# A change to a kernel

A Trainium2 kernel in raw Bass. Each change is traced through the code before it is run; then its result is given, and at the end why.

## The inputs

From the reference program:

~~~python
kernel_name = 'mk_gnn_preln_d4_gnn_r8_40f407'
~~~

The reference program's inputs, by name, type and shape:

~~~text
x: float32 [12500, 128]
src: int32 [212500]
dst: int32 [212500]
edge_attr_16: float32 [212500, 16]
edge_attr_20: float32 [212500, 20]
edge_attr_32: float32 [212500, 32]
edge_weight: float32 [212500]
L0_gnn_W_in2f: float32 [128, 128]
L0_gnn_W_f1: float32 [128, 20]
L0_gnn_b_f1: float32 [128]
L0_gnn_W_f2: float32 [128, 128]
L0_gnn_b_f2: float32 [128]
L0_gnn_W_o1: float32 [128, 128]
L0_gnn_b_o1: float32 [128]
L0_gnn_W_o2: float32 [128, 128]
L0_gnn_b_o2: float32 [128]
L1_gnn_W1: float32 [288, 128]
L1_gnn_b1: float32 [128]
L1_gnn_W2: float32 [128, 128]
L1_gnn_b2: float32 [128]
L3_gnn_coeff: float32 [64]
L3_gnn_ki: int32 [64]
L3_gnn_kj: int32 [64]
L3_gnn_ko: int32 [64]
~~~

## The kernel

This version passes the check below. Parts that the changes do not touch are left out, as marked.

~~~python
from contextlib import ExitStack
import concourse.bass as bass
from concourse import mybir
F32 = mybir.dt.float32
BF16 = mybir.dt.bfloat16
F16 = mybir.dt.float16
I32 = mybir.dt.int32
I16 = mybir.dt.int16
ALU = mybir.AluOpType
ACT = mybir.ActivationFunctionType
AX = mybir.AxisListType
P = 128
F = 128
G = 4
SLOTS = 4
BODY = G * SLOTS
DEEP = 8
BANK = 512
NRBF, NEF, NSH, NPATH = 20, 32, 16, 64
C_RBF, C_ONE, C_WEIGHT, C_SH = 0, NRBF, NRBF + 1, NRBF + 2
# ... lines 21 to 25 left out
C_SLOC = C_DST + 1
ROW = C_SLOC + 2
CARRY = C_SLOC + 1 - C_EF
S_EF, S_DST, S_SLOC = F, F + NEF, F + NEF + 1
SROW = F + CARRY
FAR = float(1 << 22)
SMU = 2.5 * 0.99 * 2.0 ** 0.5
# ... lines 33 to 40 left out
def parts_of(tensor, *columns):
    flat, parts, at = tensor[:, :, :].rearrange("p w f -> p (w f)"), [], 0
# ... lines 43 to 46 left out
    return parts
def allocate(nc, ctx, m):
    def sb(name, shape, dt=F32):
        return ctx.enter_context(nc.sbuf_tensor(name, shape, dt))
    W = m.windows
# ... lines 52 to 59 stand in the diff
    m.row_in, m.moved = Moves(nc, ctx, "row_in", DEEP), Moves(nc, ctx, "moved", DEEP)
    m.x = sb("x_nodes", [P, W, F])
    m.table = sb("node_table", [P, W, F])
    m.acc = sb("segment_sums", [P, W, F + 1])
    T = m.edge_tiles
    keys, pre_dst, pre_src, windows, some_slots = parts_of(m.acc, 2 * T, T, T, 2 * T, T)
# ... lines 66 to 69 left out
    parts = parts_of(m.table, BODY * ROW, BODY * SROW, 2 * T, m.tiles, m.tiles, m.tiles // 2)
# ... lines 71 to 78 left out
    m.ident = sb("ident", [P, P])
    m.ident_bf = sb("ident_bf", [P, P], BF16)
    m.before_bf = sb("before_bf", [P, P], BF16)
    m.before = sb("before", [P, P])
    m.ones_bf = sb("ones_bf", [P, 1], BF16)
    m.ones = sb("ones", [P, 1])
# ... lines 85 to 91 stand in the diff
    m.w_f2 = sb("w_f2", [F, F])
    m.b_f2 = sb("b_f2", [P, F])
    m.w_o1 = sb("w_o1", [F, F])
    m.b_o1 = sb("b_o1", [F, 1])
    m.b_o1_gelu = sb("b_o1_gelu", [F, 1])
    m.b_o1_lin = sb("b_o1_lin", [F, 1])
# ... lines 98 to 112 left out
    m.h_rows = dram("h_rows", [W * P, F])
    m.g_rows = dram("g_rows", [W * P, NPATH])
def tiles_of(table, tiles, t, first, last):
    return table.rearrange("(p t) c -> p t c", t=tiles)[:, bass.ds(t, G), first:last]
def window_registers(nc, eng, tile_window, t, windows):
    _, got = nc.values_load_multi_w_load_instructions(
        tile_window[0:1, bass.ds(t, G)], engines=[eng.engine], min_val=0, max_val=windows - 1,
# ... lines 120 to 128 stand in the diff
        return q * self.per + (self.head + self.per - self.per * slots)
    def start(self, eng):
        eng.sem_inc(self.sem, self.first)
    def again(self, groups):
        self.head += self.per * groups + self.first
class Moves:
    def __init__(self, nc, ctx, name, slots):
        self.sems = [ctx.enter_context(nc.semaphore(f"{name}{k}")) for k in range(slots)]
        self.head = [0] * slots
    def use(self, slots, per):
        self.slots, self.per = slots, 16 * per
    def before(self, q, k):
        return (q - k) * (self.per // self.slots) + self.head[k]
    def after(self, q, k):
        return (q - k) * (self.per // self.slots) + (self.head[k] + self.per)
    def again(self, groups):
        assert groups % self.slots == 0
        for k in range(self.slots):
            self.head[k] += self.per * (groups // self.slots)
def wait_apart(m, eng, sem, value):
    eng.wait_ge(sem, value).then_inc(m.waits_apart[eng.engine], 1)
# ... lines 150 to 168 left out
        loaded, made, cast, dve = sem("c_loaded"), sem("c_made"), sem("c_cast"), sem("c_dve")
# ... lines 170 to 178 left out
        block = ctx.enter_context(nc.Block())
# ... lines 180 to 195 left out
        def _(sp):
            for to, of in loads:
                sp.dma_start(to, of).then_inc(loaded, 16)
            sp.wait_ge(loaded, 16 * len(loads))
# ... lines 200 to 236 left out
def count_windows(nc, m, src_keys, dst_keys):
    W, T, TP = m.windows, m.edge_tiles, m.tiles
    with ExitStack() as ctx:
# ... lines 240 to 242 left out
        onehot, counted, scan = Steps(nc, ctx, "k_onehot"), Steps(nc, ctx, "k_counted", 1), sem("k_scan")
        based, tabled, blank_made = sem("k_based"), sem("k_tabled"), sem("k_blank_made")
        iotas, started_ready = sem("k_iotas"), sem("k_started_ready")
        halved, placed = sem("k_halved"), sem("k_placed")
        shifted, tile_iota, tile_iota_f, started = m.shifted, m.tile_iota, m.tile_iota_f, m.started
        oh = ctx.enter_context(nc.sbuf_tensor("count_onehot", [P, 2, 2, G, W], BF16))
# ... lines 249 to 254 left out
        banks = -(-max(T, TP) // BANK)
        pres = (m.pre_dst, m.pre_src)
        tile_windows = (m.tile_window_dst, m.tile_window_src)
        counts = [ctx.enter_context(nc.psum_tensor(f"counts{k}", [P, banks * BANK], F32)) for k in range(2)]
# ... lines 259 to 271 left out
            def _(pool):
                pool.memset(blank_d[:, :, :], 0.0)
                pool.memset(blank_s[:, :, :], 0.0)
                pool.iota(tile_iota[:, :], pattern=[[1, TP]], base=0, channel_multiplier=0).then_inc(iotas, 1)
                pool.wait_ge(iotas, 1)
                pool.memset(blank_d[:, :, C_DLOC:C_DLOC + 1], -1.0)
                pool.memset(blank_d[:, :, C_SLOC:C_SLOC + 1], -1.0)
                pool.memset(blank_d[:, :, C_POS:C_POS + 1].bitcast(I32), int(FAR)).then_inc(blank_made, 1)
                pool.memset(blank_s[:, :, S_SLOC:S_SLOC + 1], -1.0).then_inc(blank_made, 1)
# ... lines 281 to 325 left out
            def _(pe):
                pe.matmul(counts[0][0:W, 0:2], m.before[0:W, 0:W], n_f[:, :], start=True, stop=True).then_inc(based, 1)
                for k in range(2):
                    pe.wait_ge(started_ready, k + 1)
                    for c in range(0, TP, BANK):
                        n = min(BANK, TP - c)
                        last = pe.matmul(counts[1 - k][0:1, c:c + n], m.ones_bf[0:W, 0:1], started[:, c:c + n],
                                         start=True, stop=True)
                    last.then_inc(tabled, 1)
# ... lines 335 to 362 left out
def order_edges(nc, m, edges):
    W, T, TP = m.windows, m.edge_tiles, m.tiles
    with ExitStack() as ctx:
        def sb(name, shape, dt=F32):
            return ctx.enter_context(nc.sbuf_tensor(name, shape, dt))
        def bank(name, shape, dt=F32):
            return ctx.enter_context(nc.psum_tensor(name, shape, dt))
        rows = sb("o_rows", [P, SLOTS, G, ROW])
# ... lines 371 to 377 left out
        lo = sb("o_lo", [P, 2, G], I32)
        hi = sb("o_hi", [P, 2, G], I32)
        row = sb("o_row", [P, 2, G])
        none = sb("o_none", [P, G])
# ... lines 382 to 407 stand in the diff
            def make_onehot(q, k):
                v.wait_ge(turned.sem, turned.before_reuse(q, 2))
                v.wait_ge(multiplied.sem, multiplied.before_reuse(q, 2))
                v.tensor_tensor(
                    oh[:, k % 2, :, :, :],
                    m.key_windows[:, :, bass.ds(q * G, G)].unsqueeze(3).to_broadcast([P, 2, G, W]),
                    m.iota_windows[:, :].unsqueeze(1).unsqueeze(1).to_broadcast([P, 2, G, W]),
                    ALU.is_equal).then_inc(onehot.sem, 1)
            def multiply(q, k):
# ... lines 417 to 419 left out
                for key in range(2):
                    last = v.tensor_tensor(prod[:, key, :, :],
# ... lines 422 to 430 left out
            def add_rank(q, k):
                v.wait_ge(slotted.sem, slotted.before_reuse(q, 2))
                v.wait_ge(ranked.sem, ranked.after(q))
                v.wait_ge(looked.sem, looked.after(q))
# ... lines 435 to 447 stand in the diff
                v.tensor_copy(rows[:, k, :, C_DST], keys[:, 0, :])
# ... lines 449 to 455 stand in the diff
            def make_row(q, k):
                v.wait_ge(placed.sem, placed.before_reuse(q, 1))
                v.wait_ge(halved.sem, halved.after(q))
                v.scalar_tensor_tensor(row[:, :, :], lo[:, :, :], float(TP), hi[:, :, :], ALU.mult,
                                       ALU.add).then_inc(rowed.sem, 1)
            def place(q, k):
                v.wait_ge(rowed.sem, rowed.after(q))
                v.tensor_copy(rows[:, k, :, C_POS].bitcast(I32), row[:, 1, :])
                v.tensor_tensor(index[:, k, :], row[:, 0, :], none[:, :], ALU.add).then_inc(placed.sem, 1)
            multiplied.start(v)
            ranked.start(v)
# ... lines 467 to 472 stand in the diff
        def _(pe):
            def rank_and_turn(q, k):
                b = k % 2
                pe.wait_ge(multiplied.sem, multiplied.before_reuse(q, 2))
                pe.wait_ge(onehot.sem, onehot.after(q))
# ... lines 478 to 481 left out
                for key in range(2):
                    for j in range(G):
                        c = (key * G + j) * P
                        last = pe.transpose(oh_t_ps[0:W, c:c + P], oh[:, b, key, j, :], m.ident_bf[:, :])
# ... lines 486 to 501 left out
        def _(act):
            def copy(q, k):
                act.wait_ge(looked.sem, looked.before_reuse(q, 2))
                act.wait_ge(turned.sem, turned.after(q))
                act.activation(oh_t[:, k % 2, :], oh_t_ps[0:W, :], ACT.Copy).then_inc(copied.sem, 1)
            copied.start(act)
            in_step(act, T // G, SLOTS, (1, copy))
        @block.gpsimd
        def _(pool):
            def send(q, k):
                pool.wait_ge(m.blanks_d, m.blanks)
                wait_apart(m, pool, placed.sem, placed.after(q))
# ... lines 514 to 596 stand in the diff
                    last = v.tensor_tensor(window, prod_ps[b][:, 0:kept], bias, ALU.add)
# ... lines 598 to 719 stand in the diff
        def sb(name, shape, dt=F32):
            return ctx.enter_context(nc.sbuf_tensor(name, shape, dt))
        def bank(name):
            return ctx.enter_context(nc.psum_tensor(name, [P, BANK], F32))
        rows = sb("a_rows", [P, DEEP, G, ROW])
        index = sb("a_index", [P, SLOTS, G], I32)
        GP = G * P
        out, oh, oh_t, rbf_t, gelu, smu, own, filt = parts_of(
# ... lines 728 to 731 left out
        gelu, smu = (a.rearrange("p (b e) -> p b e", b=2) for a in (gelu, smu))
        oh_t = oh_t.rearrange("p (s e) -> p s e", s=SLOTS)
        rbf_t = rbf_t[0:NRBF + 1, :].rearrange("p (b e) -> p b e", b=2)
        oh_t_ps = ctx.enter_context(nc.psum_tensor("a_onehot_t_ps", [P, BANK], BF16))
        rbf_t_ps = bank("a_rbf_t_ps")
        hid_ps = [bank(f"a_hidden{b}") for b in range(2)]
        own_ps = [bank(f"a_own_ps{b}") for b in range(2)]
        filt_ps = [bank(f"a_filt_ps{b}") for b in range(2)]
# ... lines 740 to 755 stand in the diff
            def load(q, k):
                sp.wait_ge(scaled.sem, scaled.before_reuse(q, DEEP))
                wait_apart(m, sp, made.sem, made.before_reuse(q, DEEP))
                sp.dma_start(rows[:, k, :, :], tiles_of(m.by_dst, TP, q * G, 0, ROW)).then_inc(row_in.sems[k], 16)
            in_step(sp, N, DEEP, (0, load))
        @block.vector
        def _(v):
            def bias(q, k):
# ... lines 764 to 767 left out
            def make_onehot(q, k):
# ... lines 769 to 867 left out
def adding(nc, v, m, added, tile_window, totals_ps, columns):
    windows = [None] * G
    def add(j, q, k):
        acc = m.acc[:, bass.ds(windows[j], 1), 0:columns].rearrange("p w f -> p (w f)")
        v.wait_ge(added.sem, added.after(q) - added.per + j)
        v.tensor_tensor(acc, acc, totals_ps(k, j), ALU.add).then_inc(added.sem, 1)
    def add_first(summed):
        def stage(q, k):
            windows[:] = window_registers(nc, v, tile_window, q * G, m.windows)
            v.wait_ge(summed.sem, summed.after(q))
            add(0, q, k)
        return stage
    def add_next(j):
        return lambda q, k: add(j, q, k)
    return add_first, add_next
def layer0_sums(nc, m):
    TP, N = m.tiles, m.tiles // G
    with ExitStack() as ctx:
        rows = ctx.enter_context(nc.sbuf_tensor("b_rows_in", [P, SLOTS, G, SROW], F32))
        oh = ctx.enter_context(nc.sbuf_tensor("b_onehot", [P, SLOTS, G, P], F32))
        sum_ps = [ctx.enter_context(nc.psum_tensor(f"b_sum_ps{b}", [P, BANK], F32)) for b in range(SLOTS)]
# ... lines 889 to 896 stand in the diff
            def load(q, k):
                wait_apart(m, sp, summed.sem, summed.before_reuse(q, SLOTS))
                sp.dma_start(rows[:, k, :, :], tiles_of(m.by_src, TP, q * G, 0, SROW)).then_inc(row_in.sems[k], 16)
            in_step(sp, N, SLOTS, (0, load))
        @block.tensor
        def _(pe):
            def sums(q, k):
                pe.wait_ge(added.sem, added.before_reuse(q, SLOTS))
                pe.wait_ge(onehot.sem, onehot.after(q))
                for j in range(G):
                    last = pe.matmul(sum_ps[k][:, j * F:(j + 1) * F], oh[:, k, j, :], rows[:, k, j, 0:F],
# ... lines 908 to 924 left out
def layer1_edges(nc, m):
    W, TP, N = m.windows, m.tiles, m.tiles // G
    with ExitStack() as ctx:
        def sb(name, shape, dt=F32):
            return ctx.enter_context(nc.sbuf_tensor(name, shape, dt))
        def bank(name, n=1, dt=F32):
            return ctx.enter_context(nc.psum_tensor(name, [P, n * BANK], dt))
        rows = sb("c_rows", [P, DEEP, G, CARRY])
# ... lines 933 to 940 left out
        sum_ps = [bank(f"c_sum_ps{b}", 2) for b in range(2)]
        row_in, came = m.row_in, m.moved
        row_in.use(DEEP, 1)
        came.use(DEEP, G)
# ... lines 945 to 958 stand in the diff
            return sum_ps[k % 2][:, at:at + F + 1]
        @block.sync
        def _(sp):
            def load(q, k):
                wait_apart(m, sp, turned.sem, turned.before_reuse(q, DEEP))
                sp.dma_start(rows[:, k, :, :], tiles_of(m.by_src, TP, q * G, S_EF, SROW)).then_inc(row_in.sems[k], 16)
            in_step(sp, N, DEEP, (0, load))
# ... lines 966 to 977 left out
        def _(v):
            def make_index(q, k):
# ... lines 980 to 982 left out
            def make_onehot(q, k):
                v.wait_ge(turned.sem, turned.before_reuse(q, SLOTS))
                v.wait_ge(widened.sem, widened.before_reuse(q, SLOTS))
                v.tensor_tensor(oh_bf[:, k % SLOTS, :, :], rows[:, k, :, CARRY - 1:CARRY].to_broadcast([P, G, P]),
                                m.iota_nodes[:, :].unsqueeze(1).to_broadcast([P, G, P]),
                                ALU.is_equal).then_inc(onehot.sem, 1)
            def total_up(q, k):
                v.wait_ge(came.sems[k], came.after(q, k))
                v.wait_ge(owned.sem, owned.after(q))
                v.tensor_tensor(hid[:, k, :, 0:F], own_ps[k % 2][:, :].rearrange("p (g f) -> p g f", g=G),
                                hid[:, k, :, 0:F], ALU.add).then_inc(totalled.sem, 1)
# ... lines 994 to 1000 stand in the diff
            def own(q, k):
                b = k % 2
                windows = window_registers(nc, pe, m.tile_window_src, q * G, W)
                pe.wait_ge(totalled.sem, totalled.before_reuse(q, 2))
                pe.wait_ge(copied.sem, copied.after(q))
                for j in range(G):
                    to, of = own_ps[b][:, j * F:(j + 1) * F], slice(j * P, (j + 1) * P)
                    pe.matmul(to, oh_t[:, b, of], m.table[:, bass.ds(windows[j], 1), :].rearrange("p w f -> p (w f)"),
                              start=True, stop=False)
                    last = pe.matmul(to, ef_t[:, b, of], m.w1_ef[:, :], start=False, stop=True)
                last.then_inc(owned.sem, 1)
            def turn(q, k):
# ... lines 1013 to 1049 left out
def sums_by_dst(nc, m, layer, source, columns, weighted):
    W, TP, N = m.windows, m.tiles, m.tiles // G
    with ExitStack() as ctx:
        def sb(name, shape, dt=F32):
            return ctx.enter_context(nc.sbuf_tensor(name, shape, dt))
        def bank(name):
            return ctx.enter_context(nc.psum_tensor(name, [P, BANK], F32))
        rows = sb(f"d_rows_{layer}", [P, SLOTS, G, ROW])
# ... lines 1058 to 1060 left out
        sh_t_ps = [bank(f"d_sh_t_ps{b}_{layer}") for b in range(2)]
        path_ps = [bank(f"d_path_ps{b}_{layer}") for b in range(2)]
        sh_t = sb(f"d_sh_t_{layer}", [NSH, 2, G * P])
        value = sb(f"d_value_{layer}", [P, 2, G, columns])
        row_in = m.row_in
# ... lines 1066 to 1079 stand in the diff
        def _(sp):
            def load(q, k):
                wait_apart(m, sp, came.sems[k], came.before(q, k))
                if weighted:
                    sp.wait_ge(turned.sem, turned.before_reuse(q, SLOTS))
                wait_apart(m, sp, onehot.sem, onehot.before_reuse(q, SLOTS))
                sp.dma_start(rows[:, k, :, :], tiles_of(m.by_dst, TP, q * G, 0, ROW)).then_inc(row_in.sems[k], 16)
            in_step(sp, N, SLOTS, (0, load))
# ... lines 1088 to 1166 left out
        def _(act):
            def copy(q, k):
                act.wait_ge(pathed.sem, pathed.before_reuse(q, 2))
                act.wait_ge(turned.sem, turned.after(q))
                act.activation(sh_t[:, k % 2, :], sh_t_ps[k % 2][0:NSH, :], ACT.Copy).then_inc(copied.sem, 1)
            if weighted:
                copied.start(act)
                in_step(act, N, SLOTS, (1, copy))
# ... lines 1175 to 1196 stand in the diff
        stored = ctx.enter_context(nc.semaphore("stored"))
        block = ctx.enter_context(nc.Block())
        @block.sync
        def _(sp):
            sp.dma_start(out[0:full * P, :].rearrange("(w p) f -> p w f", p=P), m.x[:, 0:full, :]).then_inc(stored, 16)
            if rest:
                sp.dma_start(out[full * P:m.nodes, :], m.x[0:rest, full, :]).then_inc(stored, 16)
            sp.wait_ge(stored, 16 * (1 + (rest > 0)))
def program(nc, out, nodes, edge_count, src_keys, dst_keys, edges, **w):
    with ExitStack() as ctx:
        m = Memory()
        m.nodes, m.windows = nodes, -(-nodes // (2 * P)) * 2
        m.edge_tiles, m.tiles = edge_tiles(edge_count), ordered_tiles(edge_count, m.windows)
        allocate(nc, ctx, m)
# ... lines 1211 to 1230 stand in the diff
        store(nc, m, out)
def kernel(**inputs):
    import numpy as np
    import concourse.bacc as bacc
    from concourse.bass_utils import run_bass_kernel_spmd as run
    a = {k: np.ascontiguousarray(v) for k, v in inputs.items()}
    nodes, count = a["x"].shape[0], a["src"].shape[0]
    T, windows = edge_tiles(count), -(-nodes // (2 * P)) * 2
    x = np.zeros((windows * P, F), np.float32)
    x[:nodes] = a["x"]
    edges = np.zeros((P * T, ROW), np.float32)
# ... lines 1242 to 1264 left out
~~~

## The check

Each version is built for the chip and then run in the instruction-level simulator with its race detector on. The run must end, and the outputs must be finite and agree with the reference within bounds. A version can fail by a data race, a semaphore race, a deadlock, NaN or inf, wrong values, a read of memory that it has not written, or a refusal by the build. The simulator fills memory that was never written with NaN and refuses most reads of bytes that still belong to an earlier tile.

## Change 1, to the kernel above

~~~diff
--- before.py
+++ after.py
@@ -52,8 +52,8 @@
     m.blanks_d = ctx.enter_context(nc.semaphore("blanks_d"))
     m.blanks_s = ctx.enter_context(nc.semaphore("blanks_s"))
     m.norm_chain, m.norm_rooted = (ctx.enter_context(nc.semaphore(n)) for n in ("norm_chain", "norm_rooted"))
-    m.project_steps = [Steps(nc, ctx, f"p_{n}", head)
-                       for n, head in (("relued", 0), ("turned", 1), ("copied", 1), ("multiplied", 1), ("taken", 1))]
+    m.project_steps = [Steps(nc, ctx, f"p_{n}", before)
+                       for n, before in (("relued", 0), ("turned", 3), ("copied", 3), ("multiplied", 3), ("taken", 3))]
     m.waits_apart = {e.engine: ctx.enter_context(nc.semaphore(f"waits_apart_{n}"))
                      for n, e in (("sp", nc.sync), ("pool", nc.gpsimd), ("pe", nc.tensor))}
     m.blanks = 16 * (m.tiles // BODY)
@@ -85,7 +85,8 @@
     m.eps = sb("eps", [P, 1])
     m.tile_window_dst = sb("tile_window_dst", [1, m.tiles], I16)
     m.tile_window_src = sb("tile_window_src", [1, m.tiles], I16)
-    m.mean = sb("mean", [P, W])
+    m.stats = sb("stats", [P, W, 6])
+    m.mean, m.gap, m.std, m.shift = (sb(n, [P, W]) for n in ("mean", "gap", "std", "shift"))
     m.rstd = sb("rstd", [P, W])
     m.w_in2f = sb("w_in2f", [F, F])
     m.w_f1 = sb("w_f1", [NRBF + 1, F])
@@ -120,9 +121,9 @@
         skip_runtime_bounds_check_because="each entry is a count of 1 to `windows` bases, less one")
     return got
 class Steps:
-    def __init__(self, nc, ctx, name, head=0, per=1):
-        self.sem, self.first, self.per = ctx.enter_context(nc.semaphore(name)), head, per
-        self.head = head
+    def __init__(self, nc, ctx, name, before=0, per=1):
+        self.sem, self.per = ctx.enter_context(nc.semaphore(name)), per
+        self.head = self.first = (before + 1) * per if before else 0
     def after(self, q):
         return q * self.per + (self.head + self.per)
     def before_reuse(self, q, slots):
@@ -382,26 +383,27 @@
         rank_ps = [[bank(f"o_rank_ps{b}{k}", [P, BANK]) for k in range(2)] for b in range(2)]
         oh_t_ps = bank("o_onehot_t_ps", [P, 2 * BANK], BF16)
         look_ps = [bank(f"o_look_ps{b}", [P, BANK]) for b in range(2)]
-        row_in = [ctx.enter_context(nc.semaphore(f"o_row_in{k}")) for k in range(SLOTS)]
-        sent = [ctx.enter_context(nc.semaphore(f"o_sent{k}")) for k in range(SLOTS)]
+        row_in, sent = m.row_in, m.moved
+        row_in.use(SLOTS, 1)
+        sent.use(SLOTS, G)
         onehot = Steps(nc, ctx, "o_onehot_made")
-        turned = Steps(nc, ctx, "o_turned", head=1)
-        copied = Steps(nc, ctx, "o_copied", head=1)
-        looked = Steps(nc, ctx, "o_looked", head=1)
-        multiplied = Steps(nc, ctx, "o_multiplied", head=1)
-        ranked = Steps(nc, ctx, "o_ranked", head=1)
-        slotted = Steps(nc, ctx, "o_slotted", head=1)
-        summed = Steps(nc, ctx, "o_summed", head=1)
-        halved = Steps(nc, ctx, "o_halved")
-        rowed = Steps(nc, ctx, "o_rowed")
-        placed = Steps(nc, ctx, "o_placed", head=1)
+        turned = Steps(nc, ctx, "o_turned", before=1)
+        copied = Steps(nc, ctx, "o_copied", before=1)
+        looked = Steps(nc, ctx, "o_looked", before=1)
+        multiplied = Steps(nc, ctx, "o_multiplied", before=1)
+        ranked = Steps(nc, ctx, "o_ranked", before=1)
+        slotted = Steps(nc, ctx, "o_slotted", before=1)
+        summed = Steps(nc, ctx, "o_summed", before=1)
+        halved = Steps(nc, ctx, "o_halved", before=1)
+        rowed = Steps(nc, ctx, "o_rowed", before=1)
+        placed = Steps(nc, ctx, "o_placed", before=1)
         block = ctx.enter_context(nc.Block())
         @block.sync
         def _(sp):
             def load(q, k):
-                wait_apart(m, sp, sent[k], (q - k) * (16 * G // SLOTS))
-                sp.dma_start(rows[:, k, :, :], tiles_of(edges, T, q * G, 0, ROW)).then_inc(row_in[k], 16)
-            in_step(sp, T // G, SLOTS, (0, load))
+                wait_apart(m, sp, sent.sems[k], sent.before(q, k))
+                sp.dma_start(rows[:, k, :, :], tiles_of(edges, T, q * G, 0, ROW)).then_inc(row_in.sems[k], 16)
+            in_step(sp, T // G, SLOTS, (SLOTS, load))
             sp.wait_ge(m.blanks_s, m.blanks)
         @block.vector
         def _(v):
@@ -435,13 +437,13 @@
                 v.tensor_tensor(place_in[:, k % 2, :, :], rank[:, k % 2, :, :], looked_up(q, k)[:, :, :, 1],
                                 ALU.add).then_inc(summed.sem, 1)
             def find_slot(q, k):
-                v.wait_ge(halved.sem, halved.after(q) - 1)
+                v.wait_ge(halved.sem, halved.before_reuse(q, 1))
                 v.wait_ge(summed.sem, summed.after(q))
                 v.scalar_tensor_tensor(slot_i[:, :, :], looked_up(q, k)[:, :, :, 0], float(P),
                                        place_in[:, k % 2, :, :], ALU.mult, ALU.add).then_inc(slotted.sem, 1)
             def fill_in(q, k):
                 keys, windows = m.keys[:, :, bass.ds(q * G, G)], m.key_windows[:, :, bass.ds(q * G, G)]
-                v.wait_ge(row_in[k], (q - k) * (16 // SLOTS) + 16)
+                v.wait_ge(row_in.sems[k], row_in.after(q, k))
                 v.scalar_tensor_tensor(
                     rows[:, k, :, C_DLOC:C_SLOC + 1:C_SLOC - C_DLOC].rearrange("p g k -> p k g"),
                     windows, -float(P), keys, ALU.mult, ALU.add)
@@ -449,7 +451,7 @@
                 v.wait_ge(placed.sem, placed.before_reuse(q, 1))
                 v.tensor_scalar(none[:, :], windows[:, 0, :], 0.0, FAR, ALU.is_lt, ALU.mult)
             def halve(q, k):
-                v.wait_ge(rowed.sem, rowed.after(q) - 1)
+                v.wait_ge(rowed.sem, rowed.before_reuse(q, 1))
                 v.wait_ge(slotted.sem, slotted.after(q))
                 v.tensor_scalar(lo[:, :, :], slot_i[:, :, :], P - 1, None, ALU.bitwise_and)
                 v.tensor_scalar(hi[:, :, :], slot_i[:, :, :], 7, None, ALU.arith_shift_right).then_inc(halved.sem, 1)
@@ -467,6 +469,8 @@
             slotted.start(v)
             summed.start(v)
             placed.start(v)
+            halved.start(v)
+            rowed.start(v)
             in_step(v, T // G, SLOTS, (2, make_onehot), (0, add_rank), (0, fill_in), (0, find_slot),
                     (1, multiply), (0, halve), (1, reduce), (0, make_row), (0, place))
         @block.tensor
@@ -514,83 +518,95 @@
                 for j in range(G):
                     pool.indirect_dma_start(
                         m.by_dst, bass.IndirectOffsetOnAxis(ap=index[:, k, j:j + 1], axis=0),
-                        rows[:, k, j, :], None, bounds_check=P * TP - 1, oob_is_err=False).then_inc(sent[k], 16)
+                        rows[:, k, j, :], None, bounds_check=P * TP - 1, oob_is_err=False
+                    ).then_inc(sent.sems[k], 16)
             in_step(pool, T // G, SLOTS, (0, send))
             for k in range(SLOTS):
-                pool.wait_ge(sent[k], 16 * G * (T // G // SLOTS))
-def normalise(nc, m, layer, out):
-    W = m.windows
+                pool.wait_ge(sent.sems[k], sent.after(T // G - SLOTS + k, k))
+        row_in.again(T // G)
+        sent.again(T // G)
+def take_stats(v, m, w):
+    return v.bn_stats(m.stats[:, bass.ds(w, 1), :].rearrange("p w s -> p (w s)"),
+                      m.x[:, bass.ds(w, 1), :].rearrange("p w f -> p (w f)"))
+def first_stats(nc, m):
+    with nc.Block() as block:
+        @block.vector
+        def _(v):
+            in_step(v, m.windows, 14, (0, lambda w, k: take_stats(v, m, w)))
+def normalise(nc, m, layer):
     with ExitStack() as ctx:
         chain, rooted = m.norm_chain, m.norm_rooted
-        done = 7 * layer
-        var = ctx.enter_context(nc.sbuf_tensor(f"n_var_{layer}", [P, W], F32))
-        std = ctx.enter_context(nc.sbuf_tensor(f"n_std_{layer}", [P, W], F32))
-        spare = m.acc[:, :, 0:F]
+        done = 6 * layer
         block = ctx.enter_context(nc.Block())
-        def spread(a):
-            return a[:, :].unsqueeze(2).to_broadcast([P, W, F])
+        mean_even, mean_odd = m.stats[:, :, 1], m.stats[:, :, 4]
+        square_even, square_odd = m.stats[:, :, 2], m.stats[:, :, 5]
+        total, gap, std = m.mean, m.gap, m.std
         @block.vector
         def _(v):
-            v.tensor_reduce(m.mean[:, :], m.x[:, :, :], AX.X, ALU.add).then_inc(chain, 1)
+            v.tensor_tensor(gap[:, :], mean_even, mean_odd, ALU.subtract).then_inc(chain, 1)
+            v.tensor_tensor(total[:, :], mean_even, mean_odd, ALU.add)
+            v.tensor_tensor(std[:, :], square_even, square_odd, ALU.add)
             v.wait_ge(chain, done + 1)
-            v.tensor_scalar(m.mean[:, :], m.mean[:, :], 1.0 / F, None, ALU.mult).then_inc(chain, 1)
+            v.scalar_tensor_tensor(gap[:, :], gap[:, :], F / 4.0, gap[:, :], ALU.mult, ALU.mult).then_inc(chain, 1)
             v.wait_ge(chain, done + 2)
-            v.tensor_tensor(out, m.x[:, :, :], spread(m.mean), ALU.subtract).then_inc(chain, 1)
-            v.wait_ge(chain, done + 3)
-            v.tensor_tensor(spare, out, out, ALU.mult).then_inc(chain, 1)
-            v.wait_ge(chain, done + 4)
-            v.tensor_reduce(var[:, :], spare, AX.X, ALU.add).then_inc(chain, 1)
+            v.tensor_tensor(std[:, :], std[:, :], gap[:, :], ALU.add).then_inc(chain, 1)
             v.wait_ge(rooted, layer + 1)
             v.reciprocal(m.rstd[:, :], std[:, :]).then_inc(chain, 1)
-            v.wait_ge(chain, done + 6)
-            v.tensor_tensor(out, out, spread(m.rstd), ALU.mult).then_inc(chain, 1)
+            v.wait_ge(chain, done + 4)
+            v.scalar_tensor_tensor(m.shift[:, :], total[:, :], -0.5, m.rstd[:, :], ALU.mult,
+                                   ALU.mult).then_inc(chain, 1)
+            v.wait_ge(chain, done + 5)
+            v.sem_inc(chain, 1)
         @block.scalar
         def _(act):
-            act.wait_ge(chain, done + 5)
-            act.activation(std[:, :], var[:, :], ACT.Sqrt, bias=m.eps[:, 0:1], scale=1.0 / F).then_inc(rooted, 1)
+            act.wait_ge(chain, done + 3)
+            act.activation(std[:, :], std[:, :], ACT.Sqrt, bias=m.eps[:, 0:1], scale=1.0 / F).then_inc(rooted, 1)
+def relu_of(act, m, to, w):
+    return act.activation(to, m.x[:, bass.ds(w, 1), :].rearrange("p w f -> p (w f)"), ACT.Relu,
+                          bias=m.shift[:, bass.ds(w, 1)], scale=m.rstd[:, bass.ds(w, 1)])
 def project(nc, m, layer, weights, columns, bias, kept, rows_out, out_columns):
     W, PAIR = m.windows, 2
     with ExitStack() as ctx:
         def sb(name, shape, dt=F32):
             return ctx.enter_context(nc.sbuf_tensor(name, shape, dt))
-        h = sb(f"p_h_{layer}", [P, PAIR, F])
-        h_t = sb(f"p_h_t_{layer}", [F, PAIR, P])
+        h = sb(f"p_h_{layer}", [P, SLOTS, F])
+        h_t = sb(f"p_h_t_{layer}", [F, SLOTS, P])
         away = sb(f"p_away_{layer}", [P, PAIR, out_columns or 2])
-        turn_ps = [ctx.enter_context(nc.psum_tensor(f"p_turn{b}_{layer}", [P, BANK], F32)) for b in range(PAIR)]
-        prod_ps = [ctx.enter_context(nc.psum_tensor(f"p_prod{b}_{layer}", [P, BANK], F32)) for b in range(PAIR)]
+        turn_ps = [ctx.enter_context(nc.psum_tensor(f"p_turn{b}_{layer}", [P, BANK], F32)) for b in range(SLOTS)]
+        prod_ps = [ctx.enter_context(nc.psum_tensor(f"p_prod{b}_{layer}", [P, BANK], F32)) for b in range(SLOTS)]
         relued, turned, copied, multiplied, taken = m.project_steps
-        stored = [ctx.enter_context(nc.semaphore(f"p_stored{b}_{layer}")) for b in range(PAIR if out_columns else 0)]
+        stored = m.row_in
+        stored.use(PAIR, 1)
         block = ctx.enter_context(nc.Block())
         @block.scalar
         def _(act):
             def relu(w, b):
-                act.wait_ge(turned.sem, turned.before_reuse(w, PAIR))
-                act.activation(h[:, b, :], m.table[:, bass.ds(w, 1), :].rearrange("p w f -> p (w f)"),
-                               ACT.Relu).then_inc(relued.sem, 1)
-            in_step(act, W, PAIR, (0, relu))
+                act.wait_ge(turned.sem, turned.before_reuse(w, SLOTS))
+                relu_of(act, m, h[:, b, :], w).then_inc(relued.sem, 1)
+            in_step(act, W, SLOTS, (1, relu))
         @block.tensor
         def _(pe):
             def turn(w, b):
-                pe.wait_ge(copied.sem, copied.before_reuse(w, PAIR))
+                pe.wait_ge(copied.sem, copied.before_reuse(w, SLOTS))
                 pe.wait_ge(relued.sem, relued.after(w))
                 pe.transpose(turn_ps[b][:, 0:P], h[:, b, :], m.ident[:, :]).then_inc(turned.sem, 1)
             def multiply(w, b):
-                pe.wait_ge(taken.sem, taken.before_reuse(w, PAIR))
+                pe.wait_ge(taken.sem, taken.before_reuse(w, SLOTS))
                 pe.wait_ge(copied.sem, copied.after(w))
                 pe.matmul(prod_ps[b][:, 0:columns], h_t[:, b, :], weights, start=True,
                           stop=True).then_inc(multiplied.sem, 1)
             turned.start(pe)
             multiplied.start(pe)
-            in_step(pe, W, PAIR, (1, turn), (0, multiply))
+            in_step(pe, W, SLOTS, (2, turn), (0, multiply))
         @block.vector
         def _(v):
             def copy(w, b):
-                v.wait_ge(multiplied.sem, multiplied.before_reuse(w, PAIR))
+                v.wait_ge(multiplied.sem, multiplied.before_reuse(w, SLOTS))
                 v.wait_ge(turned.sem, turned.after(w))
                 v.tensor_copy(h_t[:, b, :], turn_ps[b][:, 0:P]).then_inc(copied.sem, 1)
             def take(w, b):
                 if out_columns:
-                    v.wait_ge(stored[b], (w - b) * (16 // PAIR))
+                    v.wait_ge(stored.sems[b % PAIR], stored.before(w, b % PAIR))
                 v.wait_ge(multiplied.sem, multiplied.after(w))
                 window = m.table[:, bass.ds(w, 1), :].rearrange("p w f -> p (w f)")
                 if kept and bias is not None:
@@ -598,122 +614,132 @@
                 elif kept:
                     last = v.tensor_copy(window, prod_ps[b][:, 0:kept])
                 if out_columns:
-                    last = v.tensor_copy(away[:, b, :], prod_ps[b][:, kept:kept + out_columns])
+                    last = v.tensor_copy(away[:, b % PAIR, :], prod_ps[b][:, kept:kept + out_columns])
                 last.then_inc(taken.sem, 1)
             copied.start(v)
             taken.start(v)
-            in_step(v, W, PAIR, (1, copy), (0, take))
+            in_step(v, W, SLOTS, (2, copy), (0, take))
         if out_columns:
             @block.sync
             def _(sp):
                 def store(w, b):
                     wait_apart(m, sp, taken.sem, taken.after(w))
                     sp.dma_start(rows_out.rearrange("(w p) c -> p w c", p=P)[:, bass.ds(w, 1), :],
-                                 away[:, b:b + 1, :]).then_inc(stored[b], 16)
+                                 away[:, b:b + 1, :]).then_inc(stored.sems[b], 16)
                 in_step(sp, W, PAIR, (0, store))
                 for b in range(PAIR):
-                    sp.wait_ge(stored[b], 16 * (W // PAIR))
+                    sp.wait_ge(stored.sems[b], stored.after(W - PAIR + b, b))
+            stored.again(W)
         for steps in m.project_steps:
             steps.again(W)
 def update_nodes(nc, m, layer):
-    W, PAIR = m.windows, 2
+    W = m.windows
     K = NPATH if layer == 3 else F
     with ExitStack() as ctx:
         def sb(name, shape, dt=F32):
             return ctx.enter_context(nc.sbuf_tensor(name, shape, dt))
-        sums = sb(f"u_sums_{layer}", [P, PAIR, K])
-        sums_t = sb(f"u_sums_t_{layer}", [K, PAIR, P])
-        gelu = sb(f"u_gelu_{layer}", [F, PAIR, P])
-        line = sb(f"u_line_{layer}", [F, PAIR, P])
-        smu = sb(f"u_smu_{layer}", [F, PAIR, P])
-        part = sb(f"u_part_{layer}", [P, PAIR, F])
-        banks = [[ctx.enter_context(nc.psum_tensor(f"u_{n}{b}_{layer}", [P, BANK], F32)) for b in range(PAIR)]
+        sums = sb(f"u_sums_{layer}", [P, SLOTS, K])
+        sums_t = sb(f"u_sums_t_{layer}", [K, SLOTS, P])
+        gelu = sb(f"u_gelu_{layer}", [F, SLOTS, P])
+        line = sb(f"u_line_{layer}", [F, SLOTS, P])
+        smu = sb(f"u_smu_{layer}", [F, SLOTS, P])
+        part = sb(f"u_part_{layer}", [P, SLOTS, F])
+        banks = [[ctx.enter_context(nc.psum_tensor(f"u_{n}{b}_{layer}", [P, BANK], F32)) for b in range(2)]
                  for n in ("turn", "hidden", "out")]
-        turn_ps, hid_ps, out_ps = banks
-        staged, turned = Steps(nc, ctx, f"u_staged_{layer}"), Steps(nc, ctx, f"u_turned_{layer}", 1)
-        copied, mapped = Steps(nc, ctx, f"u_copied_{layer}", 1), Steps(nc, ctx, f"u_mapped_{layer}", 1)
-        parted, added = Steps(nc, ctx, f"u_parted_{layer}"), Steps(nc, ctx, f"u_added_{layer}", 1)
+        turn_ps, hid_ps, out_ps = ([pair[b % 2][:, b // 2 * P:(b // 2 + 1) * P] for b in range(SLOTS)]
+                                   for pair in banks)
+        staged, turned = Steps(nc, ctx, f"u_staged_{layer}"), Steps(nc, ctx, f"u_turned_{layer}", 3)
+        copied, mapped = Steps(nc, ctx, f"u_copied_{layer}", 3), Steps(nc, ctx, f"u_mapped_{layer}", 3)
+        parted, added = Steps(nc, ctx, f"u_parted_{layer}"), Steps(nc, ctx, f"u_added_{layer}", 3)
         if layer == 0:
-            hidden, bent, summed = (Steps(nc, ctx, f"u_{n}", 1) for n in ("hidden", "bent", "summed"))
+            hidden, bent, summed = (Steps(nc, ctx, f"u_{n}", 3) for n in ("hidden", "bent", "summed"))
         weights = {0: m.w_o2, 1: m.w2, 3: m.pick_out}[layer]
         block = ctx.enter_context(nc.Block())
         @block.scalar
         def _(act):
             def stage(w, b):
-                act.wait_ge(turned.sem, turned.before_reuse(w, PAIR))
+                act.wait_ge(turned.sem, turned.before_reuse(w, SLOTS))
                 act.activation(sums[:, b, :], m.acc[:, bass.ds(w, 1), 0:K].rearrange("p w f -> p (w f)"),
                                ACT.Copy).then_inc(staged.sem, 1)
             def bend(w, b):
-                act.wait_ge(summed.sem, summed.before_reuse(w, PAIR))
+                act.wait_ge(summed.sem, summed.before_reuse(w, SLOTS))
                 act.wait_ge(hidden.sem, hidden.after(w))
-                act.activation(gelu[:, b, :], hid_ps[b][:, 0:P], ACT.Gelu, bias=m.b_o1_gelu[:, 0:1], scale=SMU)
-                act.activation(line[:, b, :], hid_ps[b][:, 0:P], ACT.Identity, bias=m.b_o1_lin[:, 0:1],
+                act.activation(gelu[:, b, :], hid_ps[b], ACT.Gelu, bias=m.b_o1_gelu[:, 0:1], scale=SMU)
+                act.activation(line[:, b, :], hid_ps[b], ACT.Identity, bias=m.b_o1_lin[:, 0:1],
                                scale=SMU_LIN).then_inc(bent.sem, 1)
             if layer == 0:
                 bent.start(act)
-                in_step(act, W, PAIR, (2, stage), (0, bend))
+                in_step(act, W, SLOTS, (4, stage), (2, bend))
             else:
-                in_step(act, W, PAIR, (0, stage))
+                in_step(act, W, SLOTS, (2, stage))
         @block.tensor
         def _(pe):
             def turn(w, b):
-                pe.wait_ge(copied.sem, copied.before_reuse(w, PAIR))
+                pe.wait_ge(copied.sem, copied.before_reuse(w, SLOTS))
                 wait_apart(m, pe, staged.sem, staged.after(w))
-                pe.transpose(turn_ps[b][0:K, 0:P], sums[:, b, :], m.ident[:, :]).then_inc(turned.sem, 1)
+                pe.transpose(turn_ps[b][0:K, :], sums[:, b, :], m.ident[:, :]).then_inc(turned.sem, 1)
             def hide(w, b):
-                pe.wait_ge(bent.sem, bent.before_reuse(w, PAIR))
+                pe.wait_ge(bent.sem, bent.before_reuse(w, SLOTS))
                 pe.wait_ge(copied.sem, copied.after(w))
-                pe.matmul(hid_ps[b][:, 0:P], m.w_o1[:, :], sums_t[:, b, :], start=True,
+                pe.matmul(hid_ps[b], m.w_o1[:, :], sums_t[:, b, :], start=True,
                           stop=True).then_inc(hidden.sem, 1)
             def map_out(w, b):
-                pe.wait_ge(added.sem, added.before_reuse(w, PAIR))
+                pe.wait_ge(added.sem, added.before_reuse(w, SLOTS))
                 if layer == 0:
                     pe.wait_ge(summed.sem, summed.after(w))
                     left = smu[:, b, :]
                 else:
                     pe.wait_ge(copied.sem, copied.after(w))
                     left = sums_t[:, b, :]
-                pe.matmul(out_ps[b][:, 0:F], left, weights[:, :], start=True, stop=True).then_inc(mapped.sem, 1)
+                pe.matmul(out_ps[b], left, weights[:, :], start=True, stop=True).then_inc(mapped.sem, 1)
             turned.start(pe)
             mapped.start(pe)
             if layer == 0:
                 hidden.start(pe)
-                in_step(pe, W, PAIR, (2, turn), (1, hide), (0, map_out))
+                in_step(pe, W, SLOTS, (4, turn), (2, hide), (0, map_out))
             else:
-                in_step(pe, W, PAIR, (1, turn), (0, map_out))
+                in_step(pe, W, SLOTS, (2, turn), (0, map_out))
         @block.vector
         def _(v):
             def copy(w, b):
                 reader = hidden if layer == 0 else mapped
-                v.wait_ge(reader.sem, reader.before_reuse(w, PAIR))
+                v.wait_ge(reader.sem, reader.before_reuse(w, SLOTS))
                 v.wait_ge(turned.sem, turned.after(w))
-                v.tensor_copy(sums_t[:, b, :], turn_ps[b][0:K, 0:P]).then_inc(copied.sem, 1)
+                v.tensor_copy(sums_t[:, b, :], turn_ps[b][0:K, :]).then_inc(copied.sem, 1)
             def sum_smu(w, b):
-                v.wait_ge(mapped.sem, mapped.before_reuse(w, PAIR))
+                v.wait_ge(mapped.sem, mapped.before_reuse(w, SLOTS))
                 v.wait_ge(bent.sem, bent.after(w))
                 v.tensor_tensor(smu[:, b, :], gelu[:, b, :], line[:, b, :], ALU.add).then_inc(summed.sem, 1)
-            def add(w, b):
-                node = m.x[:, bass.ds(w, 1), :].rearrange("p w f -> p (w f)")
-                out = out_ps[b][:, 0:F]
+            def part_up(w, b):
+                out = out_ps[b]
                 v.wait_ge(mapped.sem, mapped.after(w))
-                if layer == 3:
-                    v.tensor_tensor(node, node, out, ALU.add).then_inc(added.sem, 1)
-                    return
                 if layer == 0:
                     v.tensor_tensor(part[:, b, :], m.b_o2[:, :], out, ALU.add).then_inc(parted.sem, 1)
                 else:
                     v.scalar_tensor_tensor(part[:, b, :], m.b2[:, :],
                                            m.acc[:, bass.ds(w, 1), F:F + 1].rearrange("p w f -> p (w f)"), out,
                                            ALU.mult, ALU.add).then_inc(parted.sem, 1)
-                v.wait_ge(parted.sem, parted.after(w))
-                v.tensor_tensor(node, node, part[:, b, :], ALU.add).then_inc(added.sem, 1)
+            def add(w, b):
+                if layer == 3:
+                    v.wait_ge(mapped.sem, mapped.after(w))
+                    of = out_ps[b]
+                else:
+                    v.wait_ge(parted.sem, parted.after(w))
+                    of = part[:, b, :]
+                node = m.x[:, bass.ds(w, 1), :].rearrange("p w f -> p (w f)")
+                v.tensor_tensor(node, node, of, ALU.add).then_inc(added.sem, 1)
+            def stats(w, b):
+                v.wait_ge(added.sem, added.after(w))
+                take_stats(v, m, w)
             copied.start(v)
             added.start(v)
             if layer == 0:
                 summed.start(v)
-                in_step(v, W, PAIR, (2, copy), (1, sum_smu), (0, add))
+                in_step(v, W, SLOTS, (1, part_up), (5, copy), (3, sum_smu), (1, add), (0, stats))
+            elif layer == 1:
+                in_step(v, W, SLOTS, (1, part_up), (3, copy), (1, add), (0, stats))
             else:
-                in_step(v, W, PAIR, (1, copy), (0, add))
+                in_step(v, W, SLOTS, (0, add), (2, copy))
 def layer0_messages(nc, m):
     W, TP, N = m.windows, m.tiles, m.tiles // G
     with ExitStack() as ctx:
@@ -740,16 +766,16 @@
         row_in, sent = m.row_in, m.moved
         row_in.use(DEEP, 1)
         sent.use(SLOTS, G)
-        onehot = Steps(nc, ctx, "a_onehot_made", head=1)
-        turned = Steps(nc, ctx, "a_turned", head=3)
-        copied = Steps(nc, ctx, "a_copied", head=1)
-        hidden = Steps(nc, ctx, "a_hidden", head=1)
-        gelued = Steps(nc, ctx, "a_gelued", head=1)
-        smued = Steps(nc, ctx, "a_smued", head=1)
-        filtered = Steps(nc, ctx, "a_filtered", head=3)
-        scaled = Steps(nc, ctx, "a_scaled", head=7)
-        biased = Steps(nc, ctx, "a_biased", head=1)
-        made = Steps(nc, ctx, "a_made", head=7)
+        onehot = Steps(nc, ctx, "a_onehot_made", before=1)
+        turned = Steps(nc, ctx, "a_turned", before=3)
+        copied = Steps(nc, ctx, "a_copied", before=1)
+        hidden = Steps(nc, ctx, "a_hidden", before=1)
+        gelued = Steps(nc, ctx, "a_gelued", before=1)
+        smued = Steps(nc, ctx, "a_smued", before=1)
+        filtered = Steps(nc, ctx, "a_filtered", before=3)
+        scaled = Steps(nc, ctx, "a_scaled", before=7)
+        biased = Steps(nc, ctx, "a_biased", before=1)
+        made = Steps(nc, ctx, "a_made", before=7)
         block = ctx.enter_context(nc.Block())
         @block.sync
         def _(sp):
@@ -889,8 +915,8 @@
         row_in = m.row_in
         row_in.use(SLOTS, 1)
         onehot = Steps(nc, ctx, "b_onehot_made")
-        summed = Steps(nc, ctx, "b_summed", head=3)
-        added = Steps(nc, ctx, "b_added", head=3 * G, per=G)
+        summed = Steps(nc, ctx, "b_summed", before=3)
+        added = Steps(nc, ctx, "b_added", before=3, per=G)
         block = ctx.enter_context(nc.Block())
         @block.sync
         def _(sp):
@@ -945,14 +971,14 @@
         ones = ctx.enter_context(nc.semaphore("c_ones"))
         indexed = Steps(nc, ctx, "c_indexed")
         onehot = Steps(nc, ctx, "c_onehot_made")
-        turned = Steps(nc, ctx, "c_turned", head=7)
-        copied = Steps(nc, ctx, "c_copied", head=1)
-        owned = Steps(nc, ctx, "c_owned", head=1)
-        totalled = Steps(nc, ctx, "c_totalled", head=1)
-        widened = Steps(nc, ctx, "c_widened", head=3)
+        turned = Steps(nc, ctx, "c_turned", before=7)
+        copied = Steps(nc, ctx, "c_copied", before=1)
+        owned = Steps(nc, ctx, "c_owned", before=1)
+        totalled = Steps(nc, ctx, "c_totalled", before=1)
+        widened = Steps(nc, ctx, "c_widened", before=3)
         gelued = Steps(nc, ctx, "c_gelued")
-        summed = Steps(nc, ctx, "c_summed", head=7)
-        added = Steps(nc, ctx, "c_added", head=G, per=G)
+        summed = Steps(nc, ctx, "c_summed", before=7)
+        added = Steps(nc, ctx, "c_added", before=1, per=G)
         block = ctx.enter_context(nc.Block())
         def sums(k, j):
             at = (j // 2) * BANK + (j % 2) * (F + 1)
@@ -994,7 +1020,7 @@
             add_first, add_next = adding(nc, v, m, added, m.tile_window_src, sums, F + 1)
             v.memset(m.acc[:, :, :], 0.0).then_inc(added.sem, added.head)
             totalled.start(v)
-            in_step(v, N, DEEP, (0, add_first(summed)), (7, make_index), (0, add_next(1)), (5, make_onehot),
+            in_step(v, N, DEEP, (0, add_first(summed)), (DEEP, make_index), (0, add_next(1)), (5, make_onehot),
                     (0, add_next(2)), (2, total_up), (0, add_next(3)))
         @block.tensor
         def _(pe):
@@ -1066,14 +1092,14 @@
         row_in.use(SLOTS, 1)
         came = m.moved
         came.use(SLOTS, G)
-        onehot = Steps(nc, ctx, f"d_onehot_made_{layer}", head=3)
+        onehot = Steps(nc, ctx, f"d_onehot_made_{layer}", before=3)
         if weighted:
-            turned = Steps(nc, ctx, f"d_turned_{layer}", head=3)
-            copied = Steps(nc, ctx, f"d_copied_{layer}", head=1)
-            pathed = Steps(nc, ctx, f"d_pathed_{layer}", head=1)
-            valued = Steps(nc, ctx, f"d_valued_{layer}", head=3)
-        summed = Steps(nc, ctx, f"d_summed_{layer}", head=3)
-        added = Steps(nc, ctx, f"d_added_{layer}", head=G, per=G)
+            turned = Steps(nc, ctx, f"d_turned_{layer}", before=3)
+            copied = Steps(nc, ctx, f"d_copied_{layer}", before=1)
+            pathed = Steps(nc, ctx, f"d_pathed_{layer}", before=1)
+            valued = Steps(nc, ctx, f"d_valued_{layer}", before=3)
+        summed = Steps(nc, ctx, f"d_summed_{layer}", before=3)
+        added = Steps(nc, ctx, f"d_added_{layer}", before=1, per=G)
         block = ctx.enter_context(nc.Block())
         users = valued if weighted else summed
         @block.sync
@@ -1175,22 +1201,39 @@
         row_in.again(N)
         came.again(N)
 def keep_h(nc, m):
+    W, part = m.windows, 14
     with ExitStack() as ctx:
         relued, stored = ctx.enter_context(nc.semaphore("h_relued")), ctx.enter_context(nc.semaphore("h_stored"))
         block = ctx.enter_context(nc.Block())
+        h_rows = m.h_rows.rearrange("(w p) f -> p w f", p=P)
         @block.scalar
         def _(act):
-            act.activation(m.acc[:, :, 0:F], m.table[:, :, :], ACT.Relu).then_inc(relued, 1)
+            in_step(act, W, part, (0, lambda w, k: relu_of(
+                act, m, m.acc[:, bass.ds(w, 1), 0:F].rearrange("p w f -> p (w f)"), w).then_inc(relued, 1)))
         @block.sync
         def _(sp):
-            sp.wait_ge(relued, 1)
-            sp.dma_start(m.h_rows.rearrange("(w p) f -> p w f", p=P), m.acc[:, :, 0:F]).then_inc(stored, 16)
-            sp.wait_ge(stored, 16)
+            parts = range(0, W, part)
+            for w in parts:
+                end = min(w + part, W)
+                sp.wait_ge(relued, end)
+                sp.dma_start(h_rows[:, w:end, :], m.acc[:, w:end, 0:F]).then_inc(stored, 16)
+            sp.wait_ge(stored, 16 * len(parts))
 def add_sums(nc, m):
-    with nc.Block() as block:
+    W, part = m.windows, 14
+    with ExitStack() as ctx:
+        added = ctx.enter_context(nc.semaphore("s_added"))
+        block = ctx.enter_context(nc.Block())
         @block.vector
         def _(v):
-            v.tensor_tensor(m.x[:, :, :], m.x[:, :, :], m.acc[:, :, 0:F], ALU.add)
+            parts = [slice(w, min(w + part, W)) for w in range(0, W, part)]
+            for n in range(len(parts) + 1):
+                if n < len(parts):
+                    x = m.x[:, parts[n], :]
+                    v.tensor_tensor(x, x, m.acc[:, parts[n], 0:F], ALU.add).then_inc(added, 1)
+                if n:
+                    v.wait_ge(added, n)
+                    for w in range(parts[n - 1].start, parts[n - 1].stop):
+                        take_stats(v, m, w)
 def store(nc, m, out):
     full, rest = m.nodes // P, m.nodes % P
     with ExitStack() as ctx:
@@ -1211,20 +1254,21 @@
         load_constants(nc, m, w)
         count_windows(nc, m, src_keys, dst_keys)
         order_edges(nc, m, edges)
-        normalise(nc, m, 0, m.table[:, :, :])
+        first_stats(nc, m)
+        normalise(nc, m, 0)
         project(nc, m, 0, m.w_in2f[:, :], F, None, F, None, 0)
         layer0_messages(nc, m)
         layer0_sums(nc, m)
         update_nodes(nc, m, 0)
-        normalise(nc, m, 1, m.table[:, :, :])
+        normalise(nc, m, 1)
         project(nc, m, 1, m.w1_ab[:, :], 2 * F, m.b1[:, :], F, m.b_rows, F)
         layer1_edges(nc, m)
         update_nodes(nc, m, 1)
-        normalise(nc, m, 2, m.table[:, :, :])
+        normalise(nc, m, 2)
         keep_h(nc, m)
         sums_by_dst(nc, m, 2, m.h_rows, F, False)
         add_sums(nc, m)
-        normalise(nc, m, 3, m.table[:, :, :])
+        normalise(nc, m, 3)
         project(nc, m, 3, m.pick_in[:, :], NPATH, None, 0, m.g_rows, NPATH)
         sums_by_dst(nc, m, 3, m.g_rows, NPATH, True)
         update_nodes(nc, m, 3)
~~~

### Trace

1. Hunks, in order.
- `project_steps` takes `before` 0/3/3/3/3.
- `m.stats` [P,W,6], `gap`, `std` and `shift` are added.
- `Steps` now sets `head = first = (before+1)*per`, or 0.
- `order_edges` uses the shared `Moves` semaphores, gives `halved` and `rowed` starts, and puts `load` at lag 4.
- `normalise` works from `bn_stats` results, six `chain` counts per layer. `relu_of` reads `m.x`.
- `project` has four slots, eight banks, and `stored = m.row_in`.
- `update_nodes` has four slots over two banks per role, with `part_up`, `add` and `stats` split.
- Later hunks convert `head=` to `before=`, move `make_index` to lag 8, and split `keep_h` and `add_sums` in parts of 14. The program calls `first_stats`.

2. `Steps`: with before=1, per=1, head is 2. `before_reuse(0,2)` is 1 and `after(0)` is 3. A start adds 2, so the reuse wait passes and the first real increment makes 3. With before=3 and four slots, head is 4 and `before_reuse(0,4)` is 1. After `again(W)`, head is W+8; the semaphore stands at W+4 and the next start adds 4. These agree. For `added` with before=3, per=4, head is 16, and `add` waits for q*4+16+j. The layer 1 memset increments by `added.head`, so it follows. The memsets of layer 0 and of the `d` sums are left out, as are the uses of `k_counted`.

3. Are `halved` and `rowed` seeded? `halved.start(v)` and `rowed.start(v)` give 2 each. `find_slot(0)` waits for `halved.before_reuse(0,1)` = 2; `halve(0)` makes 3; `make_row(0)` waits for 3. `find_slot(1)` waits for 3. The pair closes.

4. `Moves` in `order_edges`: `sent.use(4,4)` gives per=64. `before(4,0)` = 4*16 = 64, which is one group of four scatters. The final wait is `after(N-4+k,k)` = 16N. `again(N)` adds 64*(N/4) = 16N. `row_in` likewise ends at 4N per slot. In `project`, `stored.before(2,0)` is 16 above head, so `away[0]` is reused only after its own store. `again(W)` asserts W even, which `program` supplies.

5. `normalise` arithmetic: with 64 even and 64 odd elements, columns 1/4 are means and 2/5 are the squared sums. The combined sum is squares + gap²*F/4, where 64*64/128 = 32 = F/4. The Sqrt applies 1/F and eps, and `shift` = -0.5*(mean sum)*rstd. `relu_of` gives relu(rstd*x+shift), as intended. Counts: gap 1, gap squared 2, std 3, reciprocal 4, shift 5, `sem_inc` 6, so `done = 6*layer` holds. The second `std` write has no increment, but its reader waits for a later Vector instruction's count; `lo` before `hi` in `halve` has the same form. All stats are written before the block begins: by `first_stats`, `update_nodes` or `add_sums`.

6. `project` order: PE runs turn(s+2), multiply(s); Vector runs copy(s+2), take(s). turn(4) needs copied(0), and multiply(4) needs taken(0). Every wait looks backward. Banks are 4+4 = 8 of 2 KiB, each slot with a bank to itself. No conflict arises there.

7. `update_nodes` layer 0, for a cycle: Vector trip s is part_up(s+1), copy(s+5), sum_smu(s+3), add(s+1), stats(s). At s=-1, part_up(0) needs mapped(0). PE reaches it after turn(4) (copied(0)), hide(2) (copied(2)) and summed(0), all already issued. At s=10, part_up(11) needs turn(15) (copied(11)), hide(13) (copied(13)) and summed(11); Vector has done copies up to 14 and sums up to 12. At the end the look-ahead stages drop out. Layer 1 with copy(s+3) and layer 3 with add(s), copy(s+2) also move. No deadlock is found.

8. The banks are now shared: `pair[b % 2][:, b // 2 * P:(b // 2 + 1) * P]`. Slots 0 and 2 lie in bank 0, columns 0–127 and 128–255; slots 1 and 3 lie in bank 1. Each matmul group is a single start/stop, so clearing written bits loses no sum. The PSUM page of the Trainium skill, however, makes a PE write and a Vector or Scalar access in the same bank and quadrant a collision even at disjoint columns. Each role needs order at distance two, while the explicit waits have distance four.

9. Output role: map_out(w) against the reader at w-2. In layer 0 it waits for summed(w); sum_smu(s+3) follows part_up(s+1) on Vector, so the read of w-2 is finished. In layer 1, copied(w) follows part_up(w-2); in layer 3 copied(w) follows add(w-2). All three are ordered.

10. Hidden role: hide(w) against bend(w-2). PE issues turn(w+2) first, which waits for staged(w+2). Scalar issues stage(w+2) after bend(w-1). That closes the pair through Scalar's FIFO.

11. Turn role: turn(w) against copy(w-2), both on bank w%2, partitions 0..K-1. `pe.wait_ge(copied.sem, copied.before_reuse(w, SLOTS))` reaches only w-4. For w=2 this is 2+4+1-4 = 3, and `copied.start` already gave 4. The other wait, `staged.after(2)`, is met by Scalar, whose stage(2) waits on turned(-2), the seed alone. PE has issued only turn(0) and turn(1) before it. Nothing makes turn(2) follow copy(0), while copy(0) reads bank 0 after turned(0). Nor does anything make copy(0) wait for turn(2).

12. Does a later trip gain an edge? In layer 0, turn(10) follows hide(7), hence copied(7), and map_out(5), hence summed(5). Copy(8) comes after sum_smu(5) on Vector, so neither covers it. In layer 1, turn(10) follows map_out(7), which needs copied(7), again not 8. Layer 3 is alike. The pair stays open in all three calls.

13. The rest. `keep_h` waits for counts 14, 28, …, W, and W relus increment once each. `add_sums` takes stats after `added` reaches n. `make_index(s+8)` follows add_first(s), which waits for summed(s), though its body is left out. `in_step` is left out, so a remainder of W over 4 or 14 cannot be checked. SBUF grows modestly and no total can be formed.

14. Weighing: arithmetic, counts and slot reuse by bytes hold. The one fault is the unordered shared-bank pair turn(w)/copy(w-2), first met in `update_nodes` layer 0. Its bytes are disjoint, so it counts only if accesses are judged by bank, which the check's data race class would include. The forecast is a PSUM bank conflict, with real doubt that the schedule or the detector exposes it.

Verdict before the run: it fails with a data race (chance of passing: 46 in 100).

### Result

The version failed with a data race.

~~~text
PsumBankConflict: PSUM bank conflict (core 0): DVE READ(u_turn0_0) and the earlier PE WRITE(u_turn0_0) both use PSUM bank 0, partitions 0-31, and nothing orders them: the earlier instruction is PE instruction #20264 and engine DVE is only synchronized with PE instructions through #20262.
Prior Instruction I-4445 :  PE Matmult out=[dt.float32@u_turn0_0_set+128:[[512, 128], [1, 128]]] in=[dt.float32@ident_set:[[128, 128], [1, 128]], dt.float32@u_sums_0_set+256:[[512, 128], [1, 128]]] start_tensor_calc=True stop_tensor_calc=True is_transpose=True tile_size=(128, 128) tile_position=(0, 0)  update:S[u_turned_0]++1
Current Instruction I-4563 : DVE TensorCopy wait:S[u_turned_0]>=5 out=[dt.float32@u_sums_t_0_set:[[512, 128], [1, 128]]] in=[dt.float32@u_turn0_0_set:[[512, 128], [1, 128]]]  update:S[u_copied_0]++1
~~~

## Trying a fix

Step 11 found it: PE #20264 is turn(2), writing slot 2 at +128; the DVE read wanting u_turned_0 at 5 is copy(0). Turn needs distance two. Step 10's edge drops at the tail: hide(W-1) has no turn(W+1), leaving bend(W-3) unordered, so hide needs it too.

~~~diff
--- before.py
+++ after.py
@@ -676,9 +676,9 @@
         def _(pe):
             def turn(w, b):
-                pe.wait_ge(copied.sem, copied.before_reuse(w, SLOTS))
+                pe.wait_ge(copied.sem, copied.before_reuse(w, 2))
                 wait_apart(m, pe, staged.sem, staged.after(w))
                 pe.transpose(turn_ps[b][0:K, :], sums[:, b, :], m.ident[:, :]).then_inc(turned.sem, 1)
             def hide(w, b):
-                pe.wait_ge(bent.sem, bent.before_reuse(w, SLOTS))
+                pe.wait_ge(bent.sem, bent.before_reuse(w, 2))
                 pe.wait_ge(copied.sem, copied.after(w))
                 pe.matmul(hid_ps[b], m.w_o1[:, :], sums_t[:, b, :], start=True,
~~~

With head 4, turn(2) waits for 5, exactly copied(0); hide(w) likewise waits for bend(w-2). In layer 0, copy(s+2) needs at most mapped(s-2), issued before turn(s+4), and bend(s) needs hidden(s) and summed(s-4), so no cycle forms; layers 1 and 3 look backward too. Seeds, totals and space are unchanged. The output role keeps its order through the tail. The remaining risk is a fault in the later hunks, such as make_index at lag 8, which this failure hid. Chance of passing: 80 in 100.

The patched version passed the check.

The run passes, so the check is quiet with both waits at distance two. The hide edit was not tested alone, and its tail case guesses at `in_step`. "copy(s+2) needs at most mapped(s-2)" is false: it also waits for turned(s+2) and follows sum_smu(s-1), hence hidden(s-1), all issued before turn(s+4). The patch cures the fault, giving up only look-ahead of turn and hide past two windows; not run on a chip.

## Why change 1 failed

The rule is on the PSUM page of the Trainium skill: two engines on one bank and quadrant collide, whatever the columns. Before the change each role had `PAIR` buffers in banks of their own, and its waits counted two, so reuse of a buffer was also reuse of its bank. The same rule decides the hidden role. That page records wrong read data and error 1004 on trn2 when such accesses overlap, so on a chip the results could be wrong whenever the two meet in time; not run there.

The trace in hindsight. The forecast was right. Step 11 decided it, and the result settles step 14's doubt whether accesses are judged by bank. Step 10 is false for the last window: "PE issues turn(w+2) first" fails at w = W-2 and at w = W-1, if stages drop out at the end as step 7 assumes (`in_step` is left out), but only at W-1 is the order lost. The last turn is W-1; stage(W-1) precedes bend(W-3), and map_out(W-4) covers only bend(W-4), so hide(W-1) against bend(W-3) is open. On that assumption step 14's "The one fault" is false too: there are two. No run showed the second; the patched version closes it with `bent.before_reuse(w, 2)`. Step 5 also misnames a write: the `std` write without an increment is the first one, the sum of `square_even` and `square_odd`, while the second raises `chain` to `done + 3`; its argument about the reader holds for the first.

To carry over. When a change packs more slots into shared PSUM banks, check that each use of a bank and quadrant is ordered against the other engine's previous use of it, by a wait of its own or indirectly. Here successive windows alternate between two banks, so the distance is two, the number of banks, and not four, the number of slots. Test any indirect ordering on the last trips, where look-ahead stages may be missing.
